# A change to a kernel

A Trainium2 kernel in raw Bass. Each change is traced through the code before it is run; then its result is given, and at the end why.

## The inputs

The reference program's inputs, by name, type and shape:

~~~text
L0_attn_X: float32 [32, 256, 128]
L0_attn_Wq: float32 [128, 1024]
L0_attn_bq: float32 [1024]
L0_attn_Wk: float32 [128, 1024]
L0_attn_Wv: float32 [128, 1024]
L0_attn_Wproj: float32 [1024, 128]
L0_attn_bproj: float32 [128]
L0_attn_Wr: float32 [128, 160]
L0_attn_br: float32 [160]
L0_attn_b_nd: float32 [10, 128]
L0_ffn_router_w: float32 [8, 128]
L0_ffn_w1: float32 [8, 512, 128]
L0_ffn_b1: float32 [8, 512]
L0_ffn_w2: float32 [8, 128, 512]
L0_ffn_b2: float32 [8, 128]
~~~

## The kernel

This version passes the check below. Parts that the changes do not touch are left out, as marked.

~~~python
from contextlib import ExitStack
import concourse.bass as bass
from concourse import mybir
ALU = mybir.AluOpType
ACT = mybir.ActivationFunctionType
AX_X = mybir.AxisListType.X
F32 = mybir.dt.float32
F32R = mybir.dt.float32r
U32 = mybir.dt.uint32
I32 = mybir.dt.int32
P = 128
BANK = 512
# ... lines 13 to 22 left out
def build(nc, X, Wq, bq, Wk, Wv, Wproj, bproj, Wr, br, b_nd, router_w, w1, b1, w2, b2, out):
    B, T, E = X.shape
    NB, WIN = b_nd.shape
    H = Wr.shape[1] // NB
    DQ = Wq.shape[1] // H
    NX, FF, _ = w1.shape
    TILES = B * T // P
    PAIRS = H // 2
    QUADS = H // 4
    FC = FF // P
    BLOCKS = B * T // BANK
    PER = BANK // P
    TOP = 2
    ROWS = BANK // 2
    RT = ROWS // P
    STEPS = B * T // ROWS
    PLACES = (TOP * B * T - NX) // ROWS + NX
    SURE = TOP * B * T // ROWS
    HALF = B // 2 + 2
    GROUPS = H // PER
# ... lines 43 to 52 left out
    with ctx:
        top = [((nc.sbuf_base + 31) // 32) * 32]
# ... lines 55 to 69 left out
        basis = sb("basis", [RS, BANK], F32R)
# ... lines 71 to 75 left out
        place = sb("place", [P, TILES, TOP], U32)
        wtop = sb("wtop", [P, TILES, TOP])
        owner = sb("owner", [1, PLACES + 1], U32)
# ... lines 79 to 83 left out
        extra = sb("extra", [P, H, 2 * P])
        top[0] = extra_at
        w2_raw = sb("w2_raw", [P, NX, FF])
        val_at = top[0]
        val = sb("val", [P, 2, H * DQ])
        rT0 = sb("rT0", [RS, GROUPS // 2, 2, T], F32R)
        probT_at = top[0]
        probT = sb("probT", [P, 4, 3 * P])
        low_at = top[0]
        low = sb("low", [P, LB, 2])
        total = sb("total", [P, PB, 2])
        inv = sb("inv", [P, PB, 2])
        qk_at = top[0]
        qk = sb("qk", [P, 2, 2, T])
        prob_at = top[0]
        prob = sb("prob", [P, PB, 2 * P])
        xq = sb("xq", [P, T])
        xq_hi = sb("xq_hi", [P, 2, T], F32R)
        xq_lo = sb("xq_lo", [P, 2, T], F32R)
        upto = sb("upto", [P, P])
        keep = sb("keep", [P, 3 * P])
        between = top[0]
        gst = sb("gst", [P, 4, BANK])
        logit_at = top[0]
        logit = sb("logit", [P, LB, 2 * P])
        r_raw = sb("r_raw", [RP, BANK])
        r_hi = sb("r_hi", [RP, BANK], F32R)
        r_lo = sb("r_lo", [RP, BANK], F32R)
        rT1 = sb("rT1", [RS, GROUPS // 2, 2, T], F32R)
        headT_at = top[0]
        headT = sb("headT", [P, 2, T])
        xrow_at = top[0]
        xrow = sb("xrow", [P, XR, PER, E])
        between_end = top[0]
        rT = (rT0, rT1)
        yget_at = top[0]
        yget = sb("yget", [P, 2, PER, TOP, E])
        top[0] += 64
        weights_at = top[0]
        w2b = sb("w2b", [P, WEIGHTS, ROW2])
        placed = sb("placed", [P, ROWS_AHEAD, RT, E])
        w1b = sb("w1b", [P, 2, 2 * FF], F32R)
# ... lines 126 to 132 stand in the diff
        hid = sb("hid", [P, 2, FC, ROWS])
        top[0] = xrow_at
        yrow = sb("yrow", [P, 2, RT, E])
        assert top[0] <= between_end, (top[0], between_end)
        top[0] = yget_at
        w1raw = sb("w1raw", [P, WEIGHTS, RAW1])
        xb_hi0 = sb("xb_hi0", [P, ROWS], F32R)
        xb_lo0 = sb("xb_lo0", [P, ROWS], F32R)
        xb_hi, xb_lo = (xb_hi0, xb_hi1), (xb_lo0, xb_lo1)
        assert top[0] <= weights_at
        top[0] = yget_at
        w_raw = sb("w_raw", [P, 2, FF])
        lgT_at = top[0]
        w_turned = sb("w_turned", [P, 2, FF])
        assert top[0] <= weights_at
        top[0] = lgT_at
        lgT = sb("lgT", [P, BANK])
        top[0] = weights_at + 4 * 2 * ROW2
        w2t = sb("w2t", [P, NX, FF])
        assert top[0] <= nc.sbuf_usable_end
        top[0] = weights_at
        lg = sb("lg", [P, TILES, NX])
        ones = sb("ones", [P, P])
        lower = sb("lower", [P, P])
        zero = sb("zero", [P, P])
        bproj_bc = sb("bproj_bc", [P, E])
        b1T = sb("b1T", [P, NX * FC])
        rank = sb("rank", [P, NX])
        numi = sb("numi", [P, PLACES], I32)
        assert top[0] <= weights_at + 4 * 2 * ROW2
        lg2 = sb("lg2", [P, TILES, NX])
        one2 = sb("one2", [P, TILES, NX])
        one1 = sb("one1", [P, TILES, NX])
        scan = [sb(f"scan{n}", [P, TILES, NX]) for n in range(2)]
        chosen = sb("chosen", [P, TILES, NX])
        m1 = sb("m1", [P, TILES])
        m2 = sb("m2", [P, TILES])
        r1 = sb("r1", [P, TILES])
        ex = sb("ex", [P, TILES])
        den = sb("den", [P, TILES])
        tally = sb("tally", [P, NX])
        counts = sb("counts", [P, 2, NX])
# ... lines 175 to 179 left out
        owner_f = sb("owner_f", [1, PLACES])
        num = sb("num", [P, PLACES])
        steps = sb("steps", [P, STEPS])
        assert top[0] <= nc.sbuf_usable_end
        top[0] = xrow_at
        past = sb("past", [1, PLACES, NX])
        top[0] = prob_at
        wqk_r = sb("wqk_r", [P, 2, H * DQ])
        top[0] = qk_at
        wv_r = sb("wv_r", [P, H * DQ])
        top[0] = val_at
# ... lines 191 to 197 left out
        top[0] = probT_at
        xn = sb("xn", [P, 3, PER, P])
        assert top[0] <= low_at
        top[0] = logit_at
# ... lines 202 to 204 left out
        top[0] = headT_at
# ... lines 206 to 218 left out
        ps = ctx.enter_context(nc.psum_tensor("ps", [P, 8, BANK], F32))
        ROW = 2 * P
        skew = nc.dram_tensor("skew", [2 * H * P * ROW], F32)
        x_place = nc.dram_tensor("x_place", [PLACES * ROWS + ROWS, E], F32)
        y_place = nc.dram_tensor("y_place", [PLACES * ROWS, E], F32)
# ... lines 224 to 295 left out
        added = sem("added")
# ... lines 297 to 305 left out
        g_made = [sem(f"g_made{u}") for u in range(2 * GROUPS)]
# ... lines 307 to 318 left out
        skew_out = [sem(f"skew_out{n}") for n in range(2)]
        skew_in = [sem(f"skew_in{u}") for u in range(2 * GROUPS)]
        logit_made = sem("logit_made")
        prob_made = sem("prob_made")
        inv_made = sem("inv_made")
        norm_made = sem("norm_made")
        pT_psum = sem("pT_psum")
        pT_made = sem("pT_made")
        head_psum = sem("head_psum")
        head_made = sem("head_made")
        out_psum = sem("out_psum")
        attn_added = sem("attn_added")
        out_done = sem("out_done")
        XT_BANK, LGT_BANK, LG_BANK, W2_BANK, BASIS_BANK = (4, 6), 2, 3, (0, 1), 5
        H_BANK, Y_BANK, XB_BANK = (0, 1, 2, 3), (4, 5), (7, 6)
        S_BANK, PT_BANK, KEY_BANK, HEAD_BANK, MISC_BANK = ((0, 1), (2, 3)), 4, 5, 6, 7
        Q_MEAN_BANK, K_MEAN_BANK, V_MEAN_BANK, WR_MEAN_BANK = (0, 1), (2, 3), (0, 1), 7
        UNITS = [(0, 0, "v", 0, 0, 0), (0, 1, "g", 2, 1, 0), (0, 2, "r", 0, 0, 1), (0, 3, "g", 3, 0, 0),
                 (1, 0, "v", 0, 1, 0), (1, 1, "g", 3, 1, 0),
                 (2, 0, "v", 1, 0, 0), (2, 1, "g", 0, 0, 1), (2, 3, "g", 0, 1, 1),
                 (3, 0, "v", 1, 1, 0), (3, 1, "g", 1, 0, 1), (3, 2, "g", 1, 1, 1), (3, 3, "g", 2, 0, 1)]
        START = [(kind, k, t, 0) for _, _, kind, k, t, ahead in UNITS if ahead]
        POSITIONS_OWN = [(g, t) for _, _, kind, g, t, ahead in UNITS if kind == "g" and not ahead]
        POSITIONS_DVE = [(g, t) for _, place, kind, g, t, _ in UNITS if kind == "g" and place == 1]
        POSITIONS_AHEAD = [(g, t) for _, _, kind, g, t, ahead in UNITS if kind == "g" and ahead]
        LAG = 2
        COUNT_AT = 2
        TURN_AT = {4 * i + d: 2 * i + (d == 2) for i in range(NX // 2) for d in (1, 2)}
        ALL, UNIT_AT, TURN_UNIT = list(START), {}, []
        for i in range(B):
            for d, place_at, kind, k, t, ahead in UNITS:
                if ahead and i + 1 == B:
                    continue
                UNIT_AT.setdefault((4 * i + d, place_at), []).append(len(ALL))
                ALL.append((kind, k, t, i + ahead))
                if (d, place_at) == (1, 1) and i == COUNT_AT:
                    UNIT_AT[4 * i + d, 2] = [len(ALL)]
                    ALL.append(("c", 0, 0, i))
                if (d, place_at) in ((1, 1), (2, 1)) and 4 * i + d in TURN_AT:
                    UNIT_AT[4 * i + d, 4 - d] = [len(ALL)]
                    TURN_UNIT.append(len(ALL))
                    ALL.append(("w", TURN_AT[4 * i + d], 0, i))
        DS = 4 * B
        MOVES = (1, 3, 3, 3)
# ... lines 363 to 374 stand in the diff
            kind, k, t, seq = ALL[n]
            if kind == "v":
                engine.wait_ge(val_made, 4 * seq + (2 * k + t + 1))
            elif kind == "r":
                engine.wait_ge(r_copied, seq + 1)
            elif kind == "g":
                engine.wait_ge(g_made[2 * k + t], seq + 1)
            elif kind == "w":
                engine.wait_ge(w_made, k + 1)
            else:
                engine.wait_ge(counts_taken, 1)
        block = ctx.enter_context(nc.Block())
        @block.sync
        def _(sp):
            x_v = X.rearrange("b (u p) e -> p (b u) e", p=P)
            def load_x(q):
                sp.dma_start(acc[:, 16 * q:16 * q + 16, :], x_v[:, 16 * q:16 * q + 16, :]).then_inc(x_in[q], 16)
            sp.dma_start(rw_r[:, :], router_w).then_inc(small_in, 16)
            sp.dma_start(b_r[:, :], b_nd).then_inc(small_in, 16)
            sp.dma_start(b1_r[:, :], b1.rearrange("e (c f) -> (e c) f", c=FC)).then_inc(small_in, 16)
            load_x(0)
            sp.dma_start(br_row[:, :], br.partition_broadcast(1)).then_inc(wr_in, 16)
            sp.dma_start(wr_r[:, :], Wr).then_inc(wr_in, 16)
            load_x(1)
            sp.dma_start(bq_row[:, :], bq.partition_broadcast(1)).then_inc(wq_in, 16)
            sp.dma_start(wqk_r[:, 0, :], Wq).then_inc(wq_in, 16)
            load_x(2)
            load_x(3)
            sp.dma_start(wqk_r[:, 1, :], Wk).then_inc(wk_in, 16)
            sp.dma_start(wv_r[:, :], Wv).then_inc(wv_in, 16)
            sp.wait_ge(fill_made, 1)
            sp.dma_start(skew_rows(0, 0, H, P, P, ROW),
                         fill[:, :].unsqueeze(1).broadcast_to([P, H, P])).then_inc(filled, 16)
            def write_unit(i, g, t):
                sp.wait_ge(g_made[2 * g + t], i + 1)
                wait_from(sp, skew_in[2 * g + t], i * 16)
                src = gst[:, 2 * (g % 2) + t, :].rearrange("p (h j) -> p h j", h=PER)
                sp.dma_start(skew_rows(t, PER * g, PER, 0, P, ROW), src).then_inc(skew_out[t], 16)
                if t == 1:
                    sp.dma_start(skew_rows(t, PER * g, PER, P, P, ROW), src).then_inc(skew_out[t], 16)
            def read_unit(i, g, t):
                sp.wait_ge(skew_out[t], (i * GROUPS + g + 1) * 16 * (t + 1))
# ... lines 417 to 423 left out
                        read_unit(i, *units[n - 1])
                read_unit(i, *units[-1])
            def spread_weights(seq):
                par = seq % 2
                sp.wait_ge(r_low, seq + 1)
                for u in range(2 * GROUPS):
                    wait_from(sp, g_made[u], seq - 1)
                for s, part in enumerate((r_hi, r_hi, r_lo)):
                    for a in range(2):
                        sp.dma_start(rT[par][s * PER * NB:(s + 1) * PER * NB, :, a, :].bitcast(F32),
                                     part[a * PER * NB:(a + 1) * PER * NB, :].bitcast(F32).rearrange("p (k q) -> p k q", q=T)
                                     ).then_inc(r_in[par], 16)
            out_v = out.rearrange("b (u p) e -> p (b u) e", p=P)
            def store(n):
                sp.wait_ge(added, 2 * TOP * (n + 1))
                sp.wait_ge(attn_added, QUADS * (2 * n + 2))
                sp.dma_start(out_v[:, PER * n:PER * n + PER, :], acc[:, PER * n:PER * n + PER, :]).then_inc(out_done, 16)
            zeros = zero[:, :].unsqueeze(1).broadcast_to([P, RT, E])
            zero_v = x_place[:, :].rearrange("(n p r) e -> n p r e", p=P, r=RT)
            def zero_block(n):
                sp.dma_start(zero_v[n, :, :, :], zeros).then_inc(zeroed, 16)
            def zero_pads(experts_of):
                sp.wait_ge(owner_made, 1)
                for e in experts_of:
                    row = sp.value_load(pad_row[0:1, e:e + 1], min_val=0, max_val=PLACES * ROWS)
                    sp.dma_start(x_place[bass.ds(row, ROWS), :].rearrange("(p r) e -> p r e", r=RT), zeros).then_inc(zeroed, 16)
            def fetch_rows(n):
                wait_from(sp, spread[n % XR], n // XR * 128)
                sp.dma_start(xrow[:, n % XR, :, :], x_v[:, PER * n:PER * n + PER, :]).then_inc(xrow_in[n % XR], 16)
            def load_turn(e):
                if e >= 2:
                    sp.wait_ge(misc_psum, TURN_UNIT[e - 2] + 1)
                sp.dma_start(w_raw[:, e % 2, :].rearrange("f (c h) -> f c h", c=FC),
                             w1[e, :, :].rearrange("(c f) h -> f c h", c=FC)).then_inc(w_in[e % 2], 16)
            def store_turn(e):
                sp.wait_ge(w_made, e + 1)
                sp.dma_start(w1_d[e, :, 0:FF], w_turned[:, e % 2, :]).then_inc(w_out[e % 2], 16)
            def others(q):
                if q - 1 in TURN_AT:
                    store_turn(TURN_AT[q - 1])
                    if TURN_AT[q - 1] + 2 < NX:
                        load_turn(TURN_AT[q - 1] + 2)
# ... lines 466 to 473 stand in the diff
                    if block_at[n] + 4 == q:
                        store(n)
            def sequence(i, more=True):
                others(4 * i)
                write_unit(i, *POSITIONS_OWN[0])
                write_unit(i, *POSITIONS_OWN[1])
                if more:
                    spread_weights(i + 1)
                read_unit(i, *POSITIONS_OWN[0])
                read_unit(i, *POSITIONS_OWN[1])
                others(4 * i + 1)
                if i == HALF - 1:
                    first_rows(1)
                positions(i, POSITIONS_OWN[2:])
                others(4 * i + 2)
                if i == HALF - 1:
                    first_rows(2)
                if more:
                    positions(i + 1, POSITIONS_AHEAD[:2])
                    others(4 * i + 3)
                    if i == HALF - 1:
                        first_rows(3)
                    positions(i + 1, POSITIONS_AHEAD[2:])
                else:
                    others(4 * i + 3)
            spread_weights(0)
            sp.dma_start(w2_raw[:, :, :], w2.rearrange("e h f -> h e f")).then_inc(w2_in, 16)
            sp.dma_start(wproj[:, :, :], Wproj.rearrange("(k d) e -> d k e", d=P)).then_inc(proj_in, 16)
            sp.dma_start(bproj_bc[:, :], bproj.partition_broadcast(P)).then_inc(bproj_in, 16)
            sp.wait_ge(filled, 16)
            write_unit(0, *POSITIONS_AHEAD[0])
            sp.wait_ge(w2_psum, NX)
            read_unit(0, *POSITIONS_AHEAD[0])
            positions(0, POSITIONS_AHEAD[1:])
            sp.wait_ge(w2_made, NX)
            sp.dma_start(w2_d[:, :, 0:FF].rearrange("e p c -> p e c"), w2t[:, :, :]).then_inc(w2_put, 16)
            load_turn(0)
            load_turn(1)
            sp.wait_ge(small_made, 3)
            sp.dma_start(w1_d[:, :, FF:RAW1].rearrange("e p c -> p e c"),
                         b1T[:, :].rearrange("p (e c) -> p e c", c=FC)).then_inc(biases_put, 16)
            sp.dma_start(w2_d[:, :, FF:ROW2].rearrange("e p c -> p e c"), b2.partition_broadcast(P)).then_inc(biases_put, 16)
            sp.wait_ge(zero_made, 1)
            expert = {}
            def first_weights(b):
                g = b % WEIGHTS
                wait_from(sp, w1_low, b - WEIGHTS + 1)
                e = expert[b] = sp.value_load(owner[0:1, b:b + 1], min_val=0, max_val=NX - 1)
                sp.dma_start(w1raw[:, g, :], w1_d[bass.ds(e, 1), :, :].rearrange("a p c -> p (a c)")
                             ).then_inc(w1raw_in[g], 16)
            def second_weights(b):
                g = b % WEIGHTS
                wait_from(sp, y_made, b - WEIGHTS + 1)
                sp.dma_start(w2b[:, g, :], w2_d[bass.ds(expert[b], 1), :, :].rearrange("a p c -> p (a c)")
                             ).then_inc(w2b_in[g], 16)
            xp_v = x_place[:, :].rearrange("(u p) e -> p u e", p=P)
            yp_v = y_place[:, :].rearrange("(u p) e -> p u e", p=P)
            def block_rows(b, v):
                wait_from(sp, xb_psum, b - (ROWS_AHEAD - 1))
                sp.dma_start(placed[:, v, 0:RT, :], xp_v[:, RT * b:RT * b + RT, :]).then_inc(rows_in[v], 16)
            def block_out(b, u):
                sp.wait_ge(y_made, b + 1)
                sp.dma_start(yp_v[:, RT * b:RT * b + RT, :], yrow[:, u, :, :]).then_inc(y_out[u], 16)
            def experts(b, u, v):
                if b + WEIGHTS < PLACES:
# ... lines 539 to 547 stand in the diff
                    for u in range(2):
                        sp.wait_ge(w_out[u], NX // 2 * 16)
                    sp.wait_ge(biases_put, 32)
                    sp.wait_ge(w2_put, 16)
                    for n in range(XR):
                        sp.wait_ge(spread[n], TILES * TOP // XR * 16)
# ... lines 554 to 565 stand in the diff
            for b in range(PLACES):
                experts(b, b % 2, b % ROWS_AHEAD)
            block_out(PLACES - 1, (PLACES - 1) % 2)
            for i in range(HALF, B):
                sequence(i, i + 1 < B)
            for n in range(BLOCKS):
                if block_at[n] + 4 >= DS:
                    store(n)
            sp.wait_ge(out_done, 16 * BLOCKS)
        XN_DVE = (5, 6, 8, 9, 11, 12, 14, 15)
        def xn_ready(engine, k):
            dve_blocks = sum(1 for b in XN_DVE if b <= k)
            if k in XN_DVE:
                engine.wait_ge(xn_dve, dve_blocks)
            else:
                engine.wait_ge(xn_pool, k + 1 - dve_blocks)
        @block.gpsimd
        def _(pool):
            nc.gpsimd.memset(ident[:, :], 0.0).then_inc(const_made, 1)
            nc.gpsimd.memset(flip[:, :], 0.0).then_inc(const_made, 1)
            nc.gpsimd.memset(ones[:, :], 1.0).then_inc(const_made, 1)
            nc.gpsimd.memset(minus[:, :], -1.0).then_inc(const_made, 1)
            pool.wait_ge(const_made, 4)
            nc.gpsimd.affine_select(out=ident[:, :], in_=ident[:, :], compare_op=ALU.not_equal, fill=1.0, base=0,
                                    pattern=[[-1, P]], channel_multiplier=1).then_inc(const_made, 1)
            nc.gpsimd.affine_select(out=flip[:, :], in_=flip[:, :], compare_op=ALU.not_equal, fill=1.0, base=1 - P,
                                    pattern=[[1, P]], channel_multiplier=1).then_inc(const_made, 1)
            nc.gpsimd.memset(rwT[:, :], 0.0).then_inc(rwT_zero, 1)
            nc.gpsimd.memset(fill[:, :], -NEG).then_inc(fill_made, 1)
            for t in (pick_hi, pick_lo):
                nc.gpsimd.memset(t[:, :, :], 0.0).then_inc(pick_zero, 1)
            nc.gpsimd.memset(group[:, :, :, :], 0.0).then_inc(pick_zero, 1)
            pool.wait_ge(pick_zero, 3)
            nc.gpsimd.affine_select(out=pick_hi[:, :, :], in_=pick_hi[:, :, :], compare_op=ALU.not_equal, fill=1.0, base=0,
                                    pattern=[[0, RS // NB], [-1, NB]], channel_multiplier=1).then_inc(pick_zero, 1)
            nc.gpsimd.affine_select(out=pick_lo[:, :, :], in_=pick_lo[:, :, :], compare_op=ALU.not_equal, fill=1.0, base=0,
                                    pattern=[[0, RS // NB], [-1, NB]], channel_multiplier=1).then_inc(pick_zero, 1)
            nc.gpsimd.affine_select(out=group[:, :, :, :], in_=group[:, :, :, :], compare_op=ALU.not_equal, fill=1.0, base=0,
                                    pattern=[[0, 3], [-1, PER], [0, NB]], channel_multiplier=1).then_inc(pick_made, 1)
            pool.wait_ge(pick_zero, 5)
            nc.gpsimd.memset(pick_hi[:, PER:2 * PER, :], 0.0).then_inc(pick_made, 1)
            nc.gpsimd.memset(pick_lo[:, 0:PER, :], 0.0).then_inc(pick_made, 1)
# ... lines 608 to 621 left out
            nc.gpsimd.iota(numi[:, :], [[1, PLACES]], base=0, channel_multiplier=0).then_inc(scan_const, 1)
# ... lines 623 to 673 left out
            def spread_row(m):
                n, tile, k = m // (PER * TOP), m // TOP, m % TOP
                if m == 0:
                    pool.wait_ge(route, 2)
                    pool.wait_ge(zeroed, (PLACES - SURE + NX) * 16)
# ... lines 679 to 682 left out
            def fetch_row(m):
                n, t, k = m // (PER * TOP), m // TOP % PER, m % TOP
                if m == 0:
                    pool.wait_ge(y_out[0], (PLACES + 1) // 2 * 16)
                    pool.wait_ge(y_out[1], PLACES // 2 * 16)
                if m % (PER * TOP) == 0:
                    wait_from(pool, added, 2 * TOP * (n - 1))
# ... lines 690 to 699 left out
            def moves(q):
                for m in moves_at(spread_at, q):
                    spread_row(m)
                for m in moves_at(fetch_at, q):
                    fetch_row(m)
            def sequence(i, par, start, heads=True, more=True):
                for d in range(QUADS if heads else LAG):
# ... lines 707 to 709 left out
                    if here(i, d - 1, heads, start):
                        pool.wait_ge(inv_made, i * QUADS + d)
                        norms(i, d - 1, 0)
                        norms(i, d - 1, 1)
                    if heads:
                        if 4 * i + d < BLOCKS:
# ... lines 716 to 728 left out
            for i in range(B):
                if i == HALF:
                    for b in range(PLACES):
# ... lines 732 to 735 left out
        def _(act):
# ... lines 737 to 746 left out
            def turned(k):
                act.wait_ge(xnT_psum, k + 1)
                nc.scalar.copy(xnT[:, k * BANK:(k + 1) * BANK], ps[:, XT_BANK[k % 2], :]).then_inc(xnT_made, 1)
# ... lines 750 to 759 left out
            def values(count, seq, half, tile):
                act.wait_ge(misc_psum, count + 1)
                wait_from(act, head_psum, (seq - 1) * QUADS + (half + 1) * QUADS // 2)
                nc.scalar.copy(val[:, tile, half * BANK:(half + 1) * BANK], ps[:, MISC_BANK, :]).then_inc(val_made, 1)
# ... lines 764 to 767 left out
            def positions(count, seq, g, t):
                act.wait_ge(misc_psum, count + 1)
                wait_from(act, skew_out[t], (seq * GROUPS + g - 1) * 16 * (t + 1))
# ... lines 771 to 790 left out
            def exponentials(i, pair, t):
                cols = slice(t * P, (t + 1) * P)
                act.wait_ge(logit0_made if t == 0 else logit_made, i * PAIRS + pair + 1)
                if t == 0:
                    wait_from(act, pT_psum, i * PAIRS + pair + 1 - PB // 2)
                for h in (2 * pair, 2 * pair + 1):
                    ins = nc.scalar.activation(prob[:, h % PB, cols], logit[:, h % LB, cols], ACT.Exp,
                                               scale=-1.0, bias=low[:, h % LB, t:t + 1],
                                               accum_out=total[:, h % PB, t:t + 1])
                if t == 1:
                    ins.then_inc(prob_made, 1)
            def heads_out(i, quad):
                act.wait_ge(head_psum, i * QUADS + (quad + 1))
                wait_from(act, out_psum, i * QUADS + quad)
                nc.scalar.copy(headT[:, :, :].rearrange("p n t -> p (n t)"),
                               ps[:, HEAD_BANK, :]).then_inc(head_made, 1)
            def sequence(i, start, heads=True, more=True):
                def units(d, place):
                    for n in UNIT_AT.get((4 * i + d, place), []):
                        unit(n)
                for d in range(QUADS if heads else LAG):
                    to_come = heads and (d + 1 < QUADS or more)
                    later = (i, 2 * (d + 1)) if d + 1 < QUADS else (i + 1, 0)
                    units(d, 0)
                    if to_come:
                        keys(*later)
                    if heads:
                        exponentials(i, 2 * d, 0)
                    if here(i, d - 2, heads, start):
                        heads_out(i, d - 2)
                    units(d, 1)
                    if heads:
                        exponentials(i, 2 * d, 1)
                    units(d, 2)
                    if to_come:
                        keys(later[0], later[1] + 1)
                    units(d, 3)
                    if heads:
                        exponentials(i, 2 * d + 1, 0)
                        exponentials(i, 2 * d + 1, 1)
                    if 4 * i + d == 7:
                        act.wait_ge(route, 1)
# ... lines 833 to 838 stand in the diff
                        wait_from(act, y_psum, b - 1)
                        act.wait_ge(w1_low, b + 1)
                    act.wait_ge(hid_psum, b * FC + c + 1)
                    nc.scalar.activation(hid[:, u, c, :], ps[:, H_BANK[c], 0:ROWS], ACT.Gelu,
                                         bias=b1b[:, u, c:c + 1]).then_inc(hid_made, 1)
            def high_part(b, u):
                act.wait_ge(xb_psum, b + 1)
                wait_from(act, hid_psum, (b - 1) * FC)
                nc.scalar.copy(xb_hi[u][:, :], ps[:, XB_BANK[u], 0:ROWS]).then_inc(xb_high, 1)
            deviations(0, 0, 16)
            turned(0)
            turned(1)
            unit(0)
            turned(2)
            deviations(1, 16, TILES)
            high_weights(0, 1.0)
            turned(3)
            high_weights(1, -SCALE)
            for k in range(4, BLOCKS):
                turned(k)
                if k % 4 == 1:
                    turned_logits(k // 4 - 1)
                if 0 < k - 4 < len(START):
                    unit(k - 4)
                if 7 <= k < 11:
                    turned_w2(2 * (k - 7))
                    turned_w2(2 * (k - 7) + 1)
                if k == 14:
                    act.wait_ge(wv_split, 2)
                    keys(0, 0)
            turned_logits(3)
# ... lines 870 to 877 stand in the diff
                sequence(i, 0, more=i + 1 < B)
            sequence(B, 0, heads=False, more=False)
        @block.vector
        def _(dve):
            chain = [0]
            def link(ins):
                chain[0] += 1
                ins.then_inc(route_chain, 1)
                dve.wait_ge(route_chain, chain[0])
            def take_stats(q):
                dve.wait_ge(x_in[q], 16)
                for n in range(16 * q, 16 * q + 16):
                    ins = nc.vector.bn_stats(stats[:, n, :], acc[:, n, :])
                ins.then_inc(stats_made, 1)
            def variances(lo, hi):
                s = slice(lo, hi)
                mean_e, dev_e, mean_o, dev_o = (stats[:, s, n] for n in (1, 2, 4, 5))
                link(nc.vector.tensor_tensor(mean[:, s], mean_e, mean_o, ALU.add))
                link(nc.vector.tensor_scalar(mean[:, s], mean[:, s], 0.5, None, ALU.mult))
                link(nc.vector.tensor_tensor(std[:, s], mean_e, mean_o, ALU.subtract))
                link(nc.vector.scalar_tensor_tensor(out=std[:, s], in0=std[:, s], scalar=0.25, in1=std[:, s],
                                                    op0=ALU.mult, op1=ALU.mult))
                link(nc.vector.tensor_tensor(var[:, s], dev_e, dev_o, ALU.add))
                link(nc.vector.scalar_tensor_tensor(out=var[:, s], in0=var[:, s], scalar=1.0 / E, in1=std[:, s],
                                                    op0=ALU.mult, op1=ALU.add))
                nc.vector.tensor_scalar(var[:, s], var[:, s], EPS, None, ALU.add).then_inc(var_ready, 1)
            def inverse_deviations(n, lo, hi):
                dve.wait_ge(std_ready, n + 1)
                nc.vector.reciprocal(rstd[:, lo:hi], std[:, lo:hi]).then_inc(rstd_ready, 1)
            def centre(dst, bank, cols, made):
                nc.vector.scalar_tensor_tensor(out=dst, in0=ps[:, bank, 0:cols], scalar=-1.0 / E, in1=dst,
                                               op0=ALU.mult, op1=ALU.add).then_inc(made, 1)
            take_stats(0)
            dve.wait_ge(stats_made, 1)
            variances(0, 16)
            dve.wait_ge(mean_psum, 1)
            centre(wr_r[:, :], WR_MEAN_BANK, H * NB, wr_centred)
            dve.wait_ge(wr_centred, 1)
            nc.vector.tensor_copy(wr_hi[:, :], wr_r[:, :]).then_inc(wr_split, 1)
            dve.wait_ge(small_made, 4)
            nc.vector.tensor_copy(brev_hi[:, :], brev[:, :]).then_inc(brev_split, 1)
            dve.wait_ge(wr_split, 1)
# ... lines 920 to 953 left out
            for k in range(2):
                centre(wqk_r[:, 0, k * BANK:(k + 1) * BANK], Q_MEAN_BANK[k], BANK, qk_centred)
            inverse_deviations(1, 16, TILES)
            dve.wait_ge(mean_psum, 5)
            for k in range(2):
                centre(wqk_r[:, 1, k * BANK:(k + 1) * BANK], K_MEAN_BANK[k], BANK, qk_centred)
# ... lines 960 to 962 left out
            for k in range(2):
                centre(wv_r[:, k * BANK:(k + 1) * BANK], V_MEAN_BANK[k], BANK, wv_centred)
# ... lines 965 to 990 left out
            def routing(q):
# ... lines 992 to 1033 left out
                elif q == 11:
                    per_block = [1, PLACES, NX]
# ... lines 1036 to 1038 left out
                    link(nc.vector.tensor_scalar(owner[:, 0:PLACES], owner_f[:, :], float(NX - 1), None, ALU.min))
# ... lines 1040 to 1074 left out
            def copy_probs(i, pair):
                h = 2 * pair % 4
                dve.wait_ge(pT_psum, i * PAIRS + pair + 1)
                wait_from(dve, head_psum, i * QUADS + pair // 2)
# ... lines 1079 to 1099 left out
            def positions(n):
                _, g, t, seq = ALL[n]
                dve.wait_ge(misc_psum, n + 1)
                wait_from(dve, skew_out[t], (seq * GROUPS + g - 1) * 16 * (t + 1))
                nc.vector.tensor_copy(gst[:, 2 * (g % 2) + t, :], ps[:, MISC_BANK, :]).then_inc(g_made[2 * g + t], 1)
            def inverses(i, quad):
                h = 4 * quad % PB
                dve.wait_ge(prob_made, i * PAIRS + 2 * quad + 2)
                wait_from(dve, norm_made, 8 * (i * QUADS + quad - 1))
                nc.vector.reciprocal(inv[:, h:h + 4, :], total[:, h:h + 4, :]).then_inc(inv_made, 1)
            def sequence(i, start, heads=True, more=True):
                for d in range(QUADS if heads else LAG):
                    q = QUADS * i + d
                    if here(i, d - 1, heads, start):
                        inverses(i, d - 1)
                    if heads:
                        for t in range(2):
                            dve.wait_ge(skew_in[2 * d + t], (i + 1) * 16)
                        bias_sums(i, 2 * d)
                        for n in UNIT_AT.get((q, 1), []):
                            if ALL[n][0] == "g":
                                positions(n)
                    if here(i, d - 1, heads, start):
                        copy_probs(i, 2 * (d - 1))
                    if heads:
                        if q == 4 * COUNT_AT + 1:
                            take_counts(UNIT_AT[q, 2][0])
                        bias_sums(i, 2 * d + 1)
                    if here(i, d - 1, heads, start):
                        copy_probs(i, 2 * (d - 1) + 1)
                    if here(i, d - 2, heads, start):
                        add_heads(i, d - 2)
                    if heads:
                        routing(q)
                        for j, at_q in enumerate(rows_at):
                            if at_q - 1 == q:
                                norm_rows(j)
                        for n in range(BLOCKS):
                            for later in range(TOP):
                                if add_at(n, later) == q:
                                    add_rows(n, 2 * later)
                                    add_rows(n, 2 * later + 1)
            def add_heads(i, quad):
                dve.wait_ge(out_psum, i * QUADS + (quad + 1))
                wait_from(dve, attn_added, i * QUADS + quad)
                seq = i if quad >= 0 else i - 1
                dve.wait_ge(bproj_added, seq // 2 + 1)
                x = acc[:, 2 * seq:2 * seq + 2, :]
                nc.vector.tensor_tensor(x, ps[:, HEAD_BANK, 0:2 * E].rearrange("p (t e) -> p t e", t=2), x,
                                        ALU.add).then_inc(attn_added, 1)
            def add_rows(n, d):
                k, par = d // 2, n % 2
                if d == 0:
                    dve.wait_ge(fetched[par], (n // 2 + 1) * (PER * TOP * 16))
                    dve.wait_ge(attn_added, QUADS * (2 * n + 2))
                if d >= 2:
                    dve.wait_ge(added, 2 * TOP * n + (d - 1))
                for t in (2 * (d % 2), 2 * (d % 2) + 1):
                    x = acc[:, PER * n + t, :]
                    ins = nc.vector.scalar_tensor_tensor(out=x, in0=yget[:, par, t, k, :],
                                                         scalar=wtop[:, PER * n + t, k:k + 1], in1=x,
                                                         op0=ALU.mult, op1=ALU.add)
                ins.then_inc(added, 1)
            def low_x(b, u):
                dve.wait_ge(xb_high, b + 1)
                wait_from(dve, hid_psum, (b - 1) * FC)
                nc.vector.tensor_tensor(xb_lo[u][:, :], ps[:, XB_BANK[u], 0:ROWS], xb_hi[u][:, :].bitcast(F32),
                                        ALU.subtract).then_inc(xb_low, 1)
            def block_y(b, u, k):
                dve.wait_ge(y_psum, b + 1)
                wait_from(dve, y_out[u], k * 16)
                nc.vector.tensor_tensor(yrow[:, u, :, :], ps[:, Y_BANK[u], 0:ROWS].rearrange("p (t e) -> p t e", t=RT),
                                        w2b[:, b % WEIGHTS, FF:ROW2].unsqueeze(1).broadcast_to([P, RT, E]),
                                        ALU.add).then_inc(y_made, 1)
            def experts(b, u, k):
                if b + 1 < PLACES:
                    low_x(b + 1, 1 - u)
                if b > 0:
                    block_y(b - 1, 1 - u, k if u == 1 else k - 1)
            for i in range(B):
                if i == HALF:
                    for t in range(2):
                        dve.wait_ge(skew_out[t], (HALF * GROUPS + 3 - t) * 16 * (t + 1))
                    low_x(0, 0)
                    for b in range(PLACES):
                        experts(b, b % 2, b // 2)
                    block_y(PLACES - 1, (PLACES - 1) % 2, (PLACES - 1) // 2)
                sequence(i, 0, more=i + 1 < B)
            sequence(B, 0, heads=False, more=False)
            for n in range(BLOCKS):
                for later in range(TOP):
                    if add_at(n, later) >= DS:
                        add_rows(n, 2 * later)
                        add_rows(n, 2 * later + 1)
        @block.tensor
        def _(pe):
            pe.wait_ge(const_made, 6)
            pe.wait_ge(small_in, 48)
            for n, (src, rows, cols) in enumerate(((rw_r, NX, E), (b_r, NB, WIN), (b1_r, NX * FC, P))):
                nc.tensor.transpose(ps[0:cols, n, 0:rows], src[:, :], ident[0:rows, 0:rows]).then_inc(small_psum, 1)
            pe.wait_ge(small_made, 2)
            nc.tensor.matmul(ps[0:NB, 3, 0:WIN], bT[:, :], flip[:, :], start=True, stop=True).then_inc(small_psum, 1)
            def column_sums(bank, weights, bias):
                cols = BANK if bank != WR_MEAN_BANK else H * NB
# ... lines 1204 to 1213 left out
            def router(j):
# ... lines 1215 to 1218 left out
                for c in range(PER):
                    k = PER * j + c
                    mm = nc.tensor.matmul(ps[32 * c:32 * c + 32, LGT_BANK, :], rwT[:, :], xnT[:, k * BANK:(k + 1) * BANK],
# ... lines 1222 to 1239 left out
            def turn_x(b, v, turn):
                if b == 1:
                    pe.wait_ge(attn_added, HALF * QUADS - 2)
# ... lines 1243 to 1265 left out
            def experts(b, u, k, v, turn):
                if b + 1 < PLACES:
# ... lines 1268 to 1271 left out
            def unit(count):
# ... lines 1273 to 1275 left out
                if kind == "v":
                    rows, cols = slice(tile * P, (tile + 1) * P), slice(n * BANK, (n + 1) * BANK)
# ... lines 1278 to 1298 left out
            def units(i, d, place):
                for n in UNIT_AT.get((QUADS * i + d, place), []):
# ... lines 1301 to 1318 left out
            def logits(i, quad):
                for pair in (2 * quad, 2 * quad + 1):
# ... lines 1321 to 1328 left out
            def values(i, quad):
                if quad == 0:
                    pe.wait_ge(val_made, 4 * i + 2)
                if quad == -2:
                    pe.wait_ge(val_made, 4 * i)
                pe.wait_ge(pT_made, i * PAIRS + 2 * quad + 2)
                wait_from(pe, attn_added, i * QUADS + quad)
                for pair in range(2):
                    for s in range(2):
                        q = slice(pair * T, (pair + 1) * T) if s == 0 else slice(pair * T + P, (pair + 1) * T)
                        p = slice(0, T) if s == 0 else slice(T, 3 * P)
                        for n in range(2):
                            hh = 4 * quad + 2 * pair + n
# ... lines 1342 to 1346 left out
            def outputs(i, quad):
                pe.wait_ge(head_made, i * QUADS + (quad + 1))
                for t in range(2):
                    for pair in range(2):
                        mm = nc.tensor.matmul(ps[:, HEAD_BANK, t * E:(t + 1) * E],
                                              headT[:, pair, t * P:(t + 1) * P],
                                              wproj[:, (2 * quad + pair) % PAIRS, :],
                                              start=(pair == 0), stop=(pair == 1))
                mm.then_inc(out_psum, 1)
            def sequence(i, start, heads=True, more=True):
                for d in range(QUADS if heads else LAG):
                    to_come = heads and (d + 1 < QUADS or more)
                    later = (i, 2 * (d + 1)) if d + 1 < QUADS else (i + 1, 0)
                    if to_come:
                        keys(*later)
# ... lines 1362 to 1370 left out
                    if to_come:
                        keys(later[0], later[1] + 1)
# ... lines 1373 to 1393 left out
            for k in range(2):
                column_sums(Q_MEAN_BANK[k], wqk_r[:, 0, k * BANK:(k + 1) * BANK], bq_row[:, k * BANK:(k + 1) * BANK])
# ... lines 1396 to 1399 left out
            for k in range(2):
                column_sums(K_MEAN_BANK[k], wqk_r[:, 1, k * BANK:(k + 1) * BANK], None)
# ... lines 1402 to 1405 left out
            for k in range(2):
                column_sums(V_MEAN_BANK[k], wv_r[:, k * BANK:(k + 1) * BANK], None)
            pe.wait_ge(basis_made, 2)
            for k in range(4, BLOCKS):
# ... lines 1410 to 1432 left out
            for i in range(B):
                if i == HALF:
                    unit_taken(pe, UNIT_AT[QUADS * HALF, 0][0] - 1)
                    turn_x(0, 0, 0)
                    pe.wait_ge(logit_made, HALF * PAIRS)
                    pe.wait_ge(pT_made, HALF * PAIRS - 2)
                    pe.wait_ge(key_made, HALF * PAIRS + 2)
                    for b in range(PLACES):
                        experts(b, b % 2, b // 2, b % ROWS_AHEAD, b // ROWS_AHEAD)
                    expert_out(PLACES - 1, (PLACES - 1) % 2, (PLACES - 1) // 2)
                    pe.wait_ge(y_made, PLACES)
# ... lines 1444 to 1466 left out
~~~

## The check

Each version is built for the chip and then run in the instruction-level simulator with its race detector on. The run must end, and the outputs must be finite and agree with the reference within bounds. A version can fail by a data race, a semaphore race, a deadlock, NaN or inf, wrong values, a read of memory that it has not written, or a refusal by the build. The simulator fills memory that was never written with NaN and refuses most reads of bytes that still belong to an earlier tile. The race detector takes semaphore waits and drains, with what follows from them, as order. Queue order serves between TensorE's matmuls and transposes, except in the row-tile case below; on another engine it does not order a compute instruction's write after an earlier compute instruction's read, whatever the distance. It also counts as data races, when nothing orders them, two engines on one PSUM bank and 32-partition quadrant, reads included; two matmuls from different row tiles of one tiling mode into one bank and quadrant; and two Pool instructions in which different Q7 cores both read or both write the same 16 partitions, the cores being counted from each operand's start partition. A wait on an engine's compute instruction covers its earlier compute instructions. Most reads of SBUF or PSUM bytes last written under another tensor's name are refused, padding included.

## Change 1, to the kernel above

~~~diff
--- before.py
+++ after.py
@@ -126,7 +126,7 @@
         b1b = sb("b1b", [P, 2, FC])
         weights_end = top[0]
         assert top[0] <= nc.sbuf_usable_end, (top[0], nc.sbuf_usable_end)
-        top[0] = between
+        top[0] = between + 4 * BANK
         xb_hi1 = sb("xb_hi1", [P, ROWS], F32R)
         xb_lo1 = sb("xb_lo1", [P, ROWS], F32R)
         top[0] = logit_at
@@ -363,12 +363,13 @@
         def moves_from(q):
             at_q = [q + n for n in range(DS - q) for _ in range(MOVES[(q + n) % QUADS])]
             return at_q[:TILES * TOP]
-        spread_at, fetch_at = moves_from(4 * 4), moves_from(4 * HALF + 1)
+        spread_at, fetch_at = moves_from(4 * 4 + 1), moves_from(4 * HALF + 1)
         assert spread_at[-1] < 4 * HALF - 3 and fetch_at[-1] < DS - 3
         rows_at = [spread_at[4 * j] for j in range(TILES // 2)]
         block_at = [fetch_at[8 * n + 7] for n in range(BLOCKS)]
         def add_at(n, later):
-            return max(block_at[n] + 1 + later, QUADS * (2 * n + 2) + 1)
+            own = QUADS * (2 * n + 2) + 1 if n + 1 < BLOCKS else 0
+            return max(block_at[n] + 1 + later, own)
         def moves_at(table, q):
             return [m for m, at_q in enumerate(table) if at_q == q]
         def unit_taken(engine, n):
@@ -466,8 +467,8 @@
                 for n in range(SURE, PLACES):
                     if (n - SURE) // 2 == q:
                         zero_block(n)
-                if 13 <= q < 16:
-                    zero_pads(range(3 * (q - 13), min(3 * (q - 12), NX)))
+                if 13 <= q < 17:
+                    zero_pads(range(2 * (q - 13), 2 * (q - 12)))
                 for n in range(BLOCKS):
                     if rows_at[2 * n] - 2 == q:
                         fetch_rows(n)
@@ -539,9 +540,9 @@
                     first_weights(b + WEIGHTS)
                 if b + 3 < PLACES:
                     block_rows(b + 3, (v + 3) % ROWS_AHEAD)
+                if b + 1 < PLACES:
+                    second_weights(b + 1)
                 if b > 0:
-                    if b + 1 < PLACES:
-                        second_weights(b + 1)
                     block_out(b - 1, 1 - u)
             def first_rows(d):
                 if d == 1:
@@ -554,12 +555,11 @@
                     first_weights(0)
                     block_rows(0, 0)
                 elif d == 2:
+                    first_weights(1)
                     block_rows(1, 1)
-                    first_weights(1)
+                else:
                     second_weights(0)
-                else:
                     first_weights(2)
-                    second_weights(1)
                     block_rows(2, 2)
             for i in range(HALF):
                 sequence(i)
@@ -833,6 +833,8 @@
                         nc.scalar.activation(ex[:, :], m2[:, :], ACT.Exp).then_inc(route_exp, 1)
             def experts(b, u):
                 if b + 1 < PLACES:
+                    if b == 0:
+                        act.wait_ge(skew_out[1], (HALF * GROUPS + 1) * 32)
                     high_part(b + 1, 1 - u)
                 for c in range(FC):
                     if c == 0:
@@ -870,8 +872,6 @@
             keys(0, 1)
             for i in range(B):
                 if i == HALF:
-                    for t in range(2):
-                        act.wait_ge(skew_out[t], (HALF * GROUPS + 3 - t) * 16 * (t + 1))
                     high_part(0, 0)
                     for b in range(PLACES):
                         experts(b, b % 2)
~~~

### Trace

1. Hunks in the diff's order.
   - a) `xb_hi1` and `xb_lo1` move from `between` to `between + 4 * BANK`, inside `gst`.
   - b) `spread_at` starts at 17 instead of 16. `add_at` drops its `own` bound for the last block.
   - c) `zero_pads` runs at q 13..16 with two experts each, instead of three q with three each.
   - d) SP `experts`: `second_weights(b + 1)` also runs for b = 0 and always stands before `block_out`.
   - e) `first_rows`: `first_weights(1)` precedes `block_rows(1, 1)`. `second_weights(0)` moves to d = 3 and `second_weights(1)` leaves.
   - f) ACT `experts(0)` gains a wait on `skew_out[1]` before `high_part(1, 1)`.
   - g) ACT loses its two `skew_out` waits before `high_part(0, 0)`.

2. Sizes. The copy of one bank into `headT` [P, 2, T] gives T = 256. `turned` runs k from 4 to `BLOCKS` with `turned_logits(3)` at the end, and `XN_DVE` reaches 15, so BLOCKS = 16, B = 32, TILES = 64 and HALF = 18. There are 4 quads per sequence and DS = 128. `TURN_AT` and the old pads ranges agree with NX = 8, so PLACES = 63 + 8 = 71 and SURE = 64. `w1raw` plus two 1024-byte buffers fits the 8256 bytes below `weights_at` with WEIGHTS = 3 (`w1raw`'s 6192 takes 6208; 6208 + 2048 = 8256).

3. Hunk a: which `gst` slot is now shared? A slot is 2048 bytes. `xb_hi1` and `xb_lo1` take 1024 each, so they cover slot 1 exactly. Slot `2 * (g % 2) + t` = 1 means g even, t = 1. The last such unit before the experts is (0, 1) of sequence 18, made at d = 2, place 3 of sequence 17. Its DMAs bring `skew_out[1]` to (18·4 + 1)·32. The new ACT wait asks for exactly that, and it stands before `high_part(1, 1)`, the first writer of `xb_hi1`. DVE keeps both of its waits before `low_x(0, 0)`.

4. Could increments of unit (1, 1) meet that wait early? SP issues the (1, 1) write in the second `positions` call. `read_unit(i, *units[-1])` of the first call has by then waited for `(i * GROUPS + g + 1) * 16 * (t + 1)`, the full count of (0, 1). No mixed increments can satisfy it.

5. Who next writes slot 1? Unit (2, 1) of sequence 18, by DVE at place 1. `positions` waits `misc_psum`, which PE increments after the experts loop. A wait on a PE instruction covers its earlier reads of `xb_hi1` and `xb_lo1`, and all 512 columns are rewritten before SP reads them. This closes.

6. Hunk g: does `high_part(0, 0)` need the removed waits? `xb_hi0` starts 6208 bytes past `yget_at`, over `w_turned[:, 1, :]`. Its copy waits `xb_psum` 1, which follows block 0's rows, and SP issued those only after `sp.wait_ge(w_out[u], NX // 2 * 16)`. The writes of `hid` over `logit` follow ACT's own earlier reads through `xb_high`, then `xb_low`, then `hid_psum`. The lines by which PE waits for rows and for `xb_low` are left out, but the diff does not touch them.

7. Hunk b, spread. From q = 17: 9 moves through 19, then 10 per sequence through q = 63 (119 moves), then 1, 3, 3, 2. The last is at q = 67, and `67 < 4 * HALF - 3 = 69` holds. Nine consecutive moves span at least three q, so `fetch_rows` two q early waits only for moves already placed if XR is 2; a larger ring is looser. `norm_rows` starts at 16.

8. Hunk c. Two experts at each of q 13, 14, 15, 16 give 0..7, all eight. The total stays (7 + 8)·16 = 240 on `zeroed`, and Pool's first `spread_row` is at q 17. SP's `others(16)` does not depend on Pool's moves of q 17. No cycle here.

9. Hunks d and e. `second_weights(1)` runs at b = 0 with `expert[1]` already loaded at d = 2. In a middle trip, b = 10, `second_weights(11)` waits `y_made` 9, which frees slot 11 % 3 = 2, last used by block 8. The following `block_out(9)` waits 10, so the new order adds no stall on something later. At b = 70 the guard skips it. `second_weights(0)` reads `expert[0]` set at d = 1. Closed.

10. Hunk b, `add_at`. `fetch_at` starts at 73: 9 moves through 75, 110 more through q = 119, then 1, 3, 3, 2. So `fetch_at[127]` = 123 and `block_at[15]` = 123. Before, n = 15 gave max(124, 4·32 + 1 = 129) = 129, at or past DS, so its adds ran in the tail after `sequence(B, ...)`. Now `own` = 0 gives 124 for `later` = 0 and 125 for `later` = 1. The test `add_at(n, later) == q` fires at q = 124, in sequence 31, d = 0.

11. Can `add_rows(15, 0)` proceed there? For d = 0 it has `dve.wait_ge(attn_added, QUADS * (2 * n + 2))`, which is 4·32 = 128. The diff leaves this line alone. The printed increment of `attn_added` is in `add_heads`, on DVE itself, once per quad. At q = 124 the latest call is `add_heads(31, -2)`, whose own `wait_from` names 31·4 − 2 = 122; after it the count is 123.

12. The remaining five increments come from `add_heads(31, -1)` through `add_heads(31, 3)`. Three are issued at q = 125, 126, 127 and the last two in `sequence(B, 0, heads=False)`. All stand behind the wait in DVE's stream, so 128 is never reached. For comparison, n = 14 keeps `own` = 4·30 + 1 = 121, when the count is exactly 120, its wait value. The dropped bound was what kept the last block's wait satisfiable.

13. Weighing. The moved buffers, pads and weight loads close at the quoted waits. The early add of block 15 makes DVE wait for its own later increments, on every schedule. PE and ACT then stall for DVE's results, SP's last `store` cannot finish, and the run does not end. The forecast is a deadlock near q = 124, with no earlier fault found in the printed lines.

Verdict before the run: it deadlocks (chance of passing: 3 in 100).

### Result

The version deadlocked.

~~~text
DeadlockException: Deadlock detected!
simulate(): machine quiescent with 21 timeline(s) still parked — deadlock:
  core 0 I-11910: parked on SemWait { wait: SyncWait { sync_type: semaphore, id: 192, ant_name: Some("logit0_made"), wait_mode: sem_ge_imm, wait_value: Some(251), wait_reg: None }, receive_overhead_ns: 4 }
  core 0 I-17439: parked on SemWait { wait: SyncWait { sync_type: semaphore, id: 233, ant_name: Some("attn_added"), wait_mode: sem_ge_imm, wait_value: Some(128), wait_reg: None }, receive_overhead_ns: 7 }
  core 0 I-28391: parked on SemWait { wait: SyncWait { sync_type: semaphore, id: 227, ant_name: Some("norm_made"), wait_mode: sem_ge_imm, wait_value: Some(996), wait_reg: None }, receive_overhead_ns: 12 }
  core 0 I-4295: parked on SemWait { wait: SyncWait { sync_type: semaphore, id: 200, ant_name: Some("g_made7"), wait_mode: sem_ge_imm, wait_value: Some(32), wait_reg: None }, receive_overhead_ns: 0 }
  core 0 I-7125: parked on SemWait { wait: SyncWait { sync_type: semaphore, id: 226, ant_name: Some("inv_made"), wait_mode: sem_ge_imm, wait_value: Some(125), wait_reg: None }, receive_overhead_ns: 35 }
[cut]
~~~

## Trying a fix

Steps 10 to 12 found it: `attn_added` 128 is DVE parked in `add_rows(15, 0)`. `inv_made` 125, `logit0_made` 251 and `g_made7` 32 await DVE's work at q 125. The message is cut. Restoring `own` for the last block supplies the order; `store(15)` on SP needs no change.

~~~diff
--- before.py
+++ after.py
@@ -369,5 +369,5 @@
         block_at = [fetch_at[8 * n + 7] for n in range(BLOCKS)]
         def add_at(n, later):
-            own = QUADS * (2 * n + 2) + 1 if n + 1 < BLOCKS else 0
+            own = QUADS * (2 * n + 2) + 1
             return max(block_at[n] + 1 + later, own)
         def moves_at(table, q):
~~~

For n = 15 both adds return to 129, past DS = 128, so they run after `sequence(B, 0, heads=False, more=False)` has raised `attn_added` to 128. `store(15)` stays at q 127, after SP's last unit. Other blocks are unchanged, and no space or count moves. The moved buffers, pads and weight loads close in the printed lines, but a race that the deadlock hid remains a small risk. Chance of passing: 91 in 100.

The patched version passed the check.

The run confirms the cure: with the old bound back, the run ends. It gives up block 15's early adds; the rest of the change stays, with no hunk tested alone (the patched version was not run on a chip). Lowering the wait in `add_rows` is another place, but `acc` then needs its order supplied. The reading of `logit0_made` rests on left-out lines: the body of `bias_sums` is not printed.

## Why change 1 failed

The deciding rule comes from the code: an engine cannot pass a wait whose missing increments stand behind that wait in its own stream. Before the change, `QUADS * (2 * n + 2) + 1` put the last block's adds in DVE's tail, after all increments of `attn_added`. A chip would hang too (not run): the Trainium skill's page on debugging hangs lists unsatisfiable semaphore waits as a cause.

The trace in hindsight. The forecast was right, and by the real cause. Steps 10 to 12 decided it.

One slip is in step 1: "instead of three q with three each". With NX = 8 the old ranges held three, three and two experts. The finding does not rest on it. Step 12 also misnames two calls: `add_heads(31, 2)` and `add_heads(31, 3)` are never made, since d - 2 reaches only 1. The last two increments come from `add_heads(32, -2)` and `add_heads(32, -1)`; the count of five stands.

Steps 5 and 6 rested on left-out PE lines, so "close in the printed lines" in the text of the fix says too much. Step 7 rested on an assumed ring size ("if XR is 2"). Step 11 used `wait_from`, and the calls that steps 11 and 12 count are guarded by `here`. Neither body is printed, but the count agrees with the values that the printed waits of `add_heads` name. The first result settles that the wait is never met; the moved `xb_hi1` and `xb_lo1` stay as they are in the patched version, which passed.

To carry over. When a change moves a step earlier in an engine's stream, take every wait inside the moved step, the last block included, and count the increments that can still reach its semaphore. Those of the same stream count only if they stand before the wait, and those of other engines only if they do not depend on what stands behind it.
